# Reordered prologue and first block of the gated-recurrent and MoE kernel: router transposes, weight turns, routing steps and scalar-engine work interleaved, with the router operand moved to another buffer

A Trainium2 kernel in raw Bass, reviewed for correctness before it was run.

## The reference

~~~python
import numpy as np
import jax
import jax.numpy as jnp
def _softmax(x, axis=-1):
    return jax.nn.softmax(x, axis=axis)
def _gelu(x):
    return jax.nn.gelu(x, approximate=True)
def _silu(x):
    return jax.nn.silu(x)
def _sigmoid(x):
    return jax.nn.sigmoid(x)
def _layernorm(x, axis=-1, eps=1e-05):
    m = jnp.mean(x, axis=axis, keepdims=True)
    v = jnp.var(x, axis=axis, keepdims=True)
    return (x - m) / jnp.sqrt(v + eps)
def _scatter_add(tgt, idx, src, axis=0):
    return tgt.at[idx].add(src)
def _segment_sum(src, seg, n):
    return jax.ops.segment_sum(src, seg, n)
kernel_name = 'mk_recurrent_d1_jaxref_r8_cecce7'
def setup_inputs(seed: int=0):
    np.random.seed(seed)
    _w = jnp.asarray
    def _L0_attn_setup():
        import jax, jax.numpy as jnp
        import numpy as np
        HIDDEN = 128
        EXPAND = 2
        D_REC = HIDDEN * EXPAND
        INTER = 512
        B, T = (4, 512)
        def _rmsnorm(x, w, eps=1e-06):
            var = jnp.mean(x * x, axis=-1, keepdims=True)
            return x * jax.lax.rsqrt(var + eps) * w
        def _hawk_scan(x_in, a):
            xs = jnp.moveaxis(x_in, 1, 0)
            As = jnp.moveaxis(a, 1, 0)
            def step(state, inp):
                a_t, x_t = inp
                new = a_t * state + jnp.sqrt(1.0 - a_t * a_t + 1e-08) * x_t
                return (new, new)
            init = jnp.zeros(x_in.shape[::2], dtype=x_in.dtype)
            _, ys = jax.lax.scan(step, init, (As, xs))
            return jnp.moveaxis(ys, 0, 1)
        key = jax.random.key(seed)
        ks = jax.random.split(key, 11)
        s = lambda fan: 1.0 / np.sqrt(fan)
        return {'x': jax.random.normal(ks[0], (B, T, HIDDEN), dtype=jnp.float32), 'ln1_w': jnp.ones((HIDDEN,), dtype=jnp.float32), 'ln2_w': jnp.ones((HIDDEN,), dtype=jnp.float32), 'w_in': jax.random.normal(ks[1], (D_REC, HIDDEN), dtype=jnp.float32) * s(HIDDEN), 'w_gate': jax.random.normal(ks[2], (D_REC, HIDDEN), dtype=jnp.float32) * s(HIDDEN), 'a_param': jax.random.normal(ks[3], (D_REC,), dtype=jnp.float32) * 0.1, 'w_a': jax.random.normal(ks[4], (D_REC, D_REC), dtype=jnp.float32) * s(D_REC), 'w_out': jax.random.normal(ks[5], (HIDDEN, D_REC), dtype=jnp.float32) * s(D_REC), 'w_mlp_gate': jax.random.normal(ks[6], (INTER, HIDDEN), dtype=jnp.float32) * s(HIDDEN), 'w_mlp_up': jax.random.normal(ks[7], (INTER, HIDDEN), dtype=jnp.float32) * s(HIDDEN), 'w_mlp_down': jax.random.normal(ks[8], (HIDDEN, INTER), dtype=jnp.float32) * s(INTER)}
    _L0_attn_in = _L0_attn_setup()
    def _L0_ffn_setup():
        import jax, jax.numpy as jnp
        import numpy as np
        B, S = (4, 64)
        H = 128
        I = 352
        E = 8
        K = 2
        IS = 176
        key = jax.random.key(seed)
        ks = jax.random.split(key, 8)
        def init(k, shape, fan_in):
            return (jax.random.normal(k, shape, jnp.float32) / np.sqrt(fan_in)).astype(jnp.float32)
        return {'hidden_states': jax.random.normal(ks[0], (B, S, H), jnp.float32), 'gate_w': init(ks[1], (H, E), H), 'Wg': init(ks[2], (E, H, I), H), 'Wu': init(ks[3], (E, H, I), H), 'Wd': init(ks[4], (E, I, H), I), 'Sg': init(ks[5], (H, IS), H), 'Su': init(ks[6], (H, IS), H), 'Sd': init(ks[7], (IS, H), IS)}
    _L0_ffn_in = _L0_ffn_setup()
    _d = {'L0_attn_x': _L0_attn_in['x'], 'L0_attn_ln1_w': _L0_attn_in['ln1_w'], 'L0_attn_ln2_w': _L0_attn_in['ln2_w'], 'L0_attn_w_in': _L0_attn_in['w_in'], 'L0_attn_w_gate': _L0_attn_in['w_gate'], 'L0_attn_a_param': _L0_attn_in['a_param'], 'L0_attn_w_a': _L0_attn_in['w_a'], 'L0_attn_w_out': _L0_attn_in['w_out'], 'L0_attn_w_mlp_gate': _L0_attn_in['w_mlp_gate'], 'L0_attn_w_mlp_up': _L0_attn_in['w_mlp_up'], 'L0_attn_w_mlp_down': _L0_attn_in['w_mlp_down'], 'L0_ffn_gate_w': _L0_ffn_in['gate_w'], 'L0_ffn_Wg': _L0_ffn_in['Wg'], 'L0_ffn_Wu': _L0_ffn_in['Wu'], 'L0_ffn_Wd': _L0_ffn_in['Wd'], 'L0_ffn_Sg': _L0_ffn_in['Sg'], 'L0_ffn_Su': _L0_ffn_in['Su'], 'L0_ffn_Sd': _L0_ffn_in['Sd']}
    _x0 = _d['L0_attn_x']
    _d['L0_attn_x'] = jax.random.normal(jax.random.fold_in(jax.random.key(seed), 1), (4, 1024, 128), dtype=_x0.dtype)
    del _x0
    return _d
def reference(L0_attn_x, L0_attn_ln1_w, L0_attn_ln2_w, L0_attn_w_in, L0_attn_w_gate, L0_attn_a_param, L0_attn_w_a, L0_attn_w_out, L0_attn_w_mlp_gate, L0_attn_w_mlp_up, L0_attn_w_mlp_down, L0_ffn_gate_w, L0_ffn_Wg, L0_ffn_Wu, L0_ffn_Wd, L0_ffn_Sg, L0_ffn_Su, L0_ffn_Sd):
    def _L0_attn_ref(x, ln1_w, ln2_w, w_in, w_gate, a_param, w_a, w_out, w_mlp_gate, w_mlp_up, w_mlp_down):
        import jax, jax.numpy as jnp
        import numpy as np
        HIDDEN = 128
        EXPAND = 2
        D_REC = HIDDEN * EXPAND
        INTER = 512
        B, T = (4, 512)
        def _rmsnorm(x, w, eps=1e-06):
            var = jnp.mean(x * x, axis=-1, keepdims=True)
            return x * jax.lax.rsqrt(var + eps) * w
        def _hawk_scan(x_in, a):
            xs = jnp.moveaxis(x_in, 1, 0)
            As = jnp.moveaxis(a, 1, 0)
            def step(state, inp):
                a_t, x_t = inp
                new = a_t * state + jnp.sqrt(1.0 - a_t * a_t + 1e-08) * x_t
                return (new, new)
            init = jnp.zeros(x_in.shape[::2], dtype=x_in.dtype)
            _, ys = jax.lax.scan(step, init, (As, xs))
            return jnp.moveaxis(ys, 0, 1)
        h = _rmsnorm(x, ln1_w)
        x_in = h @ w_in.T
        gate = jax.nn.sigmoid(h @ w_gate.T)
        a = jax.nn.sigmoid(a_param + x_in @ w_a.T)
        y = gate * _hawk_scan(x_in, a)
        x = x + y @ w_out.T
        h2 = _rmsnorm(x, ln2_w)
        mlp = jax.nn.silu(h2 @ w_mlp_gate.T) * (h2 @ w_mlp_up.T) @ w_mlp_down.T
        return x + mlp
    def _L0_ffn_ref(hidden_states, gate_w, Wg, Wu, Wd, Sg, Su, Sd):
        import jax, jax.numpy as jnp
        import numpy as np
        B, S = (4, 64)
        H = 128
        I = 352
        E = 8
        K = 2
        IS = 176
        b, s, h = hidden_states.shape
        x = hidden_states.reshape(-1, h)
        T = x.shape[0]
        logits = x @ gate_w
        top_v, top_i = jax.lax.top_k(logits, K)
        top_p = jax.nn.softmax(top_v, axis=-1)
        combine = jnp.zeros((T, E), x.dtype).at[jnp.arange(T)[:, None], top_i].add(top_p)
        g = jnp.einsum('th,ehi->tei', x, Wg)
        u = jnp.einsum('th,ehi->tei', x, Wu)
        d = jnp.einsum('tei,eih->teh', jax.nn.silu(g) * u, Wd)
        expert_out = jnp.einsum('te,teh->th', combine, d)
        shared = jax.nn.silu(x @ Sg) * (x @ Su) @ Sd
        return (expert_out + shared).reshape(b, s, h)
    x = L0_attn_x
    xn = _layernorm(x, axis=-1)
    s = _L0_attn_ref(xn, L0_attn_ln1_w, L0_attn_ln2_w, L0_attn_w_in, L0_attn_w_gate, L0_attn_a_param, L0_attn_w_a, L0_attn_w_out, L0_attn_w_mlp_gate, L0_attn_w_mlp_up, L0_attn_w_mlp_down)
    g = _silu(_L0_ffn_ref(xn, L0_ffn_gate_w, L0_ffn_Wg, L0_ffn_Wu, L0_ffn_Wd, L0_ffn_Sg, L0_ffn_Su, L0_ffn_Sd))
    x = x + s * g
    return x
_drawn_inputs = setup_inputs
def setup_inputs(seed=0):
    import zlib
    import numpy as np
    out = dict(_drawn_inputs(seed))
    spreads = {'L0_attn_ln1_w': (1.0, 0.2), 'L0_attn_ln2_w': (1.0, 0.2)}
    factors = {'L0_attn_a_param': 8.0}
    for name, (base, spread) in spreads.items():
        noise = np.random.default_rng([zlib.crc32(name.encode()), seed]).standard_normal(out[name].shape)
        drawn = base * np.exp(spread * noise) if base else spread * noise
        out[name] = jnp.asarray(drawn.astype(out[name].dtype))
    for name, factor in factors.items():
        out[name] = (out[name] * factor).astype(out[name].dtype)
    return out
~~~

## The kernel before

This version passed the check below.

Parts that the change does not touch are left out, as marked.

~~~python
from contextlib import ExitStack
import concourse.bass as bass
from concourse import mybir
F32 = mybir.dt.float32
F32R = mybir.dt.float32r
I32 = mybir.dt.int32
ALU = mybir.AluOpType
ACT = mybir.ActivationFunctionType
AX = mybir.AxisListType
P = 128
def gated_recurrent_moe_kernel(
    nc: bass.Bass,
    x: bass.AP,
    ln1_w: bass.AP,
    ln2_w: bass.AP,
    w_in: bass.AP,
    w_gate: bass.AP,
    a_param: bass.AP,
    w_a: bass.AP,
    w_out: bass.AP,
    w_mlp_gate: bass.AP,
    w_mlp_up: bass.AP,
# ... lines 23 to 31 left out
):
    BATCH, T, H = x.shape
    REC = w_in.shape[0]
    INTER = w_mlp_gate.shape[0]
    E, _, I = Wg.shape
    IS = Sg.shape[1]
    TOK = BATCH * T
    NT = TOK // P
    BT = 4
    BLK = BT * P
    NB = TOK // BLK
    RC = REC // P
    IC = INTER // P
    EC = -(-I // P)
    SC = -(-IS // P)
    TILES = 2 * TOK // P + E - 1
    SLOTS = TILES * P
    QT = NT // 4
    HALF = NB // 2
    BIG = 3.0e38
    ZW = 2 * EC * P
    ROOM = 2 * NT * E + TILES * E + NT * (P + 6)
# ... lines 54 to 56 left out
    slots = nc.dram_tensor("slots", (SLOTS, P), F32, kind="Internal").ap()
    moved = nc.dram_tensor("moved", (SLOTS, P), F32, kind="Internal").ap()
    with ExitStack() as ctx:
        def sb(name, shape, dt=F32):
            return ctx.enter_context(nc.sbuf_tensor(name, shape, dt))
        def sem(name):
            return ctx.enter_context(nc.semaphore(name))
        pair = [ctx.enter_context(nc.psum_tensor(f"pair{i}", [P, 2, 512], F32)) for i in range(3)]
        turned = ctx.enter_context(nc.psum_tensor("turned", [P, 512], F32))
        bytok = ctx.enter_context(nc.psum_tensor("bytok", [P, 512], F32))
# ... lines 67 to 77 left out
        NREC = 3 * RC
# ... lines 79 to 133 left out
        s_tok = results[:, 0 : NT * P].rearrange("p (t d) -> p t d", d=P)
        shared = results[:, NT * P :].rearrange("p (t d) -> p t d", d=P)
        raw_up = results[:, 2 * NT * P - E * 2 * I :].rearrange("p (e i) -> p e i", e=E)
        ssq = sb("ssq", [P, BT])
        rms2 = sb("rms2", [P, BT])
        r2 = sb("r2", [P, BT])
        h2_tok = sb("h2_tok", [P, BT, P])
        squares = h2_tok
        h2_hi = sb("h2_hi", [P, BLK], F32R)
        h2_lo = sb("h2_lo", [P, BLK], F32R)
        xT = (decay[:, 0, :], decay[:, 1, :])
        x_tile = sh_act[:, :, :].rearrange("p a b -> p (a b)")[:, 0 : 4 * P].rearrange("p (k d) -> p k d", d=P)
        xe_hi = part_hi[:, 0 : 2 * P].rearrange("p (k d) -> p k d", d=P)
        xe_lo = part_lo[:, 0 : 2 * P].rearrange("p (k d) -> p k d", d=P)
        actT = rec_room[:, 0 : 2 * EC * P].rearrange("p (k d) -> p k d", k=2)
        silu_e = rec_room[:, 2 * RC * BLK : 2 * RC * BLK + 2 * I].rearrange("p (k d) -> p k d", k=2)
        y_tile = state[:, :, :].rearrange("p a b -> p (a b)")[:, 0 : 4 * P].rearrange("p (k d) -> p k d", d=P)
        act_e = sb("act_e", [P, 2, EC * P])
        zeros = act_e[:, :, :].rearrange("p a b -> p (a b)")
        got = [
# ... lines 154 to 303 left out
        GROUPS = [(0, 2 * RC), (2 * RC, NREC), (NREC, NREC + IC), (NREC + IC, NREC + 2 * IC)]
        PAIRS = 3 + SC + IC
# ... lines 306 to 308 left out
        def _(sp):
# ... lines 310 to 326 left out
            load_quarter(3)
            sp.dma_start(raw_out[:, :], w_out).then_inc(out_loaded, 16)
            sp.dma_start(raw_down[:, :], w_mlp_down).then_inc(out_loaded, 16)
            sp.dma_start(raw_mlp[:, 0:IC, :], w_mlp_gate.rearrange("(c p) h -> p c h", p=P)).then_inc(mlp_loaded, 16)
            sp.dma_start(raw_mlp[:, IC:, :], w_mlp_up.rearrange("(c p) h -> p c h", p=P)).then_inc(mlp_loaded, 16)
            sp.wait_ge(pads_ready, 3)
            sp.dma_start(raw_shared[:, 0, 0:IS], Sg).then_inc(shared_loaded, 16)
# ... lines 334 to 345 left out
            for c in range(0, SLOTS, ZW):
                n = min(ZW, SLOTS - c)
                sp.dma_start(flat[:, c : c + n], zeros[:, 0:n]).then_inc(zeroed, 16)
            sp.wait_ge(experts_known, 1)
            sp.dma_start(x_back[:, :, :], xt).then_inc(x_again, 16)
# ... lines 351 to 379 left out
            with sp.Fori(0, NB) as f:
                store(f)
            sp.wait_ge(out_stored, 16 * NB)
        @block.gpsimd
        def _(pool):
            pool.memset(zeros[:, :], 0.0).then_inc(zeros_ready, 1)
            pool.memset(ident[:, :], 0.0).then_inc(const_step, 1)
            pool.memset(ones[:, :], 1.0).then_inc(const_step, 1)
            pool.memset(below[:, :], 1.0).then_inc(const_step, 1)
            pool.memset(rank_of[:, :, :], 0.0).then_inc(const_step, 1)
            pool.memset(raw_shared[:, :, IS:], 0.0).then_inc(pads_ready, 1)
# ... lines 391 to 393 left out
            pool.affine_select(
                out=ident[:, :], in_=ident[:, :], compare_op=ALU.not_equal, fill=1.0, base=0,
                pattern=[[-1, P]], channel_multiplier=1,
            ).then_inc(consts_ready, 1)
            pool.affine_select(
                out=below[:, :], in_=below[:, :], compare_op=ALU.is_gt, fill=0.0, base=0,
                pattern=[[1, P]], channel_multiplier=-1,
            ).then_inc(consts_ready, 1)
            pool.iota(rank_of[:, :, :], pattern=[[0, NT], [-1, E]], base=E, channel_multiplier=0,
                      allow_small_or_imprecise_dtypes=True).then_inc(consts_ready, 1)
            pool.iota(tile_no[:, :, :], pattern=[[1, TILES], [0, E]], base=0, channel_multiplier=0,
                      allow_small_or_imprecise_dtypes=True).then_inc(consts_ready, 1)
            pool.memset(restart[:, :, :], 1.0).then_inc(const_step, 1)
            pool.memset(keep[:, :], 0.0).then_inc(const_step, 1)
            pool.wait_ge(const_step, 6)
            pool.memset(restart[:, :, 0:1], 0.0).then_inc(consts_ready, 1)
            pool.memset(keep[:, 1 : NB : 2], 1.0).then_inc(consts_ready, 1)
            def weight_lo(n):
                c0, c1 = GROUPS[n]
                pool.wait_ge(w_hi_done, n + 1)
                pool.tensor_tensor(w_lo[:, c0:c1, :], scaled[:, c0:c1, :], w_hi[:, c0:c1, :].bitcast(F32),
                                   ALU.subtract).then_inc(w_lo_done, 1)
            def up_weight_lo(e):
                pool.wait_ge(up_hi_done, e + 1)
                pool.tensor_tensor(up_lo[:, e, :], raw_up[:, e, :], up_hi[:, e, :].bitcast(F32), ALU.subtract).then_inc(up_lo_done, 1)
            weight_lo(0)
            weight_lo(1)
            for e in range(4):
                up_weight_lo(e)
            pool.wait_ge(shared_split, 1)
            pool.tensor_tensor(sh_lo[:, :, :], raw_shared[:, :, :], sh_hi[:, :, :].bitcast(F32),
                               ALU.subtract).then_inc(shared_split, 1)
            weight_lo(2)
            weight_lo(3)
            for e in range(4, E):
                up_weight_lo(e)
            pool.wait_ge(zeroed, 16 * -(-SLOTS // ZW))
            pool.wait_ge(slots_known, 1)
            pool.wait_ge(xn_done, NB)
            for t in range(NT):
                for c in range(2):
                    pool.indirect_dma_start(
                        slots, bass.IndirectOffsetOnAxis(ap=slot_i[:, c, t : t + 1], axis=0), xn[:, t, :], None
                    ).then_inc(scattered, 16)
            for k in range(4):
# ... lines 439 to 465 left out
        def _(pe):
# ... lines 467 to 470 left out
            banks = [pair[0][:, 0, :], pair[0][:, 1, :], pair[1][:, 0, :], pair[1][:, 1, :]]
            def turn_weights(bank, tiles):
                for c, tile in enumerate(tiles):
                    last = pe.transpose(bank[:, c * P : (c + 1) * P], tile, ident[:, :])
                return last
            def columns(ap, count):
                return [ap[:, c * P : (c + 1) * P] for c in range(count)]
            pe.wait_ge(consts_ready, 1)
            pe.wait_ge(rec_loaded, 16 * 3)
            turn_weights(turned, [raw_a[:, c, j * P : (j + 1) * P] for j in range(RC) for c in range(RC)]).then_inc(
                waT_done, 1
            )
            turn_weights(banks[0], [raw_rec[:, c, :] for c in range(2 * RC)]).then_inc(wT_done, 1)
            pe.wait_ge(waT_taken, 1)
            for j in range(RC):
                last = pe.matmul(banks[3][:, 0:REC], raw_rec[:, j, :], wa_t[:, j, :], start=(j == 0), stop=(j == RC - 1))
            last.then_inc(wT_done, 1)
            router_banks = (bytok, pair[2][:, 0, :])
            logits_ps = pair[2][:, 1, 0 : NT * E].rearrange("p (t e) -> p t e", e=E)
# ... lines 490 to 496 left out
            def logits(b):
                pe.wait_ge(router_xT_taken, b + 1)
                for k in range(BT):
                    last = pe.matmul(logits_ps[:, b * BT + k, :], xT[b % 2][:, k * P : (k + 1) * P],
                                     raw_router[:, :], start=True, stop=True)
                last.then_inc(logits_done, 1)
            def turn_h(b):
                pe.wait_ge(h_done, b + 1)
                for k in range(BT):
                    last = pe.transpose(turned[:, k * P : (k + 1) * P], h_tok[:, k, :], ident[:, :])
                last.then_inc(hT_done, 1)
            def rec_pair(n, b=None):
                first_chunk = (2 * RC, 0, RC)[n]
                if b is not None:
# ... lines 511 to 529 left out
            def shared_up(b, ahead):
                pe.wait_ge(xT_lo_done, b + 1)
                for c in range(SC):
                    pe.wait_ge((t_decay_done, x_in_done)[c], b + 1 + min(ahead, 1))
                    for g in range(2):
                        last = split_product(pair[c][:, g, :], sh_hi[:, g, c * P : (c + 1) * P],
# ... lines 536 to 565 left out
            def mlp_down(b, alone=False):
# ... lines 567 to 570 left out
                    pe.wait_ge(mlp_act_done, b * IC + IC)
                for j in range(IC):
                    if alone:
                        pe.wait_ge(mlp_act_done, b * IC + j + 1)
                    for k in range(BT):
                        last = pe.matmul(bytok[:, k * P : (k + 1) * P], mlp_act[:, j, k * P : (k + 1) * P],
                                         wdown_t[:, j, :], start=(j == 0 and k == 0), stop=(j == IC - 1),
                                         skip_group_check=True)
                last.then_inc(mlp_out_done, 1)
            def run_block(b, ahead=2, before=1):
                project(b)
                after = b if before else None
                if ahead:
                    pe.wait_ge(hT_lo_done, b + 2)
                    rec_pair(0, after)
                    rec_pair(1, after)
                turn_block_x(b)
                if ahead:
                    rec_pair(2, after)
                if not before:
                    pe.wait_ge(shared_split, 2)
                    pe.wait_ge(w_lo_done, 4)
                shared_up(b, ahead)
                if before:
                    mlp_down(b - 1)
                turn_h2(b)
                shared_down(b)
                mlp_up(b, ahead)
            turn_h(0)
            turn_x(0)
            turn_x(1)
            pe.wait_ge(w_lo_done, 2)
            pe.wait_ge(hT_lo_done, 1)
            rec_pair(0)
            rec_pair(1)
            for b in range(NB):
                logits(b)
                if b + 2 < NB:
                    turn_x(b + 2)
            turn_h(1)
            pe.wait_ge(logits_taken, 1)
            rec_pair(2)
            pe.wait_ge(out_loaded, 32)
            pe.wait_ge(mlp_loaded, 32)
            pe.wait_ge(t_decay_done, 1)
            turn_weights(banks[0], columns(raw_out, RC)).then_inc(wT_done, 1)
            turn_weights(banks[1], columns(raw_down, IC)).then_inc(wT_done, 1)
            pe.wait_ge(x_in_done, 1)
            turn_weights(banks[2], [raw_mlp[:, c, :] for c in range(IC)]).then_inc(wT_done, 1)
            turn_weights(banks[3], [raw_mlp[:, IC + c, :] for c in range(IC)]).then_inc(wT_done, 1)
            every = chosen[:, :, :].rearrange("p e t -> p (e t)")
            pe.wait_ge(chosen_done, 1)
            pe.matmul(bytok[:, 0 : E * NT], below[:, :], every, start=True, stop=True)
            pe.matmul(bytok[:, E * NT : 2 * E * NT], ones[:, :], every, start=True, stop=True).then_inc(ranks_done, 1)
            pe.wait_ge(ranks_taken, 1)
            pe.wait_ge(wT_taken, 4)
            pe.wait_ge(scaled_done, 2)
            run_block(0, before=0)
            with pe.Fori(1, HALF) as b:
                run_block(b)
            def e_turn(i, j):
                pe.wait_ge(tile_loaded[j % 4], i * 16 + (j // 4 + 1) * 16)
                pe.transpose(turned[:, 0:P], x_tile[:, j % 4, :], ident[:, :]).then_inc(eT_done, 1)
            expert_regs = [pe.alloc_register(f"expert{k}") for k in range(4)]
            hi_flat = up_hi[:, :, :].rearrange("p e i -> p (e i)")
            lo_flat = up_lo[:, :, :].rearrange("p e i -> p (e i)")
            wd_flat = wd_sb[:, :, :].rearrange("p e i -> p (e i)")
            def e_up(i, j, turn_next=True):
                pe.reg_load(expert_regs[j % 4], expert_i[0:1, bass.ds(i * 4 + j, 1)])
                e = pe.snap(expert_regs[j % 4], min_val=0, max_val=E - 1)
# ... lines 641 to 695 left out
        def _(act):
# ... lines 697 to 700 left out
            def root_of_mean_square(n):
                act.wait_ge(msq_done, n + 1)
                half = slice(n * NT // 2, (n + 1) * NT // 2)
                act.activation(rms1[:, half], msq[:, half], ACT.Sqrt, bias=tiny[:, 1:2]).then_inc(rms1_done, 1)
            def take(dst, src, scale=1.0):
                return act.activation(dst.rearrange("p a b -> p (a b)"), src, ACT.Copy, scale=scale)
            def take_x(b):
                act.wait_ge(router_xT_done, b + 1)
                if b >= 2:
                    act.wait_ge(logits_done, b - 1)
                act.activation(xT[b % 2], (bytok[:, :], pair[2][:, 0, :])[b % 2], ACT.Copy).then_inc(router_xT_taken, 1)
            def h_hi(b):
                act.wait_ge(hT_done, b + 1)
                act.activation(hT_hi[:, :], turned[:, :], ACT.Copy).then_inc(hT_hi_done, 1)
            def weight_hi(n):
                c0, c1 = GROUPS[n]
                act.activation(w_hi[:, c0:c1, :], scaled[:, c0:c1, :], ACT.Copy).then_inc(w_hi_done, 1)
            def up_weight_hi(e):
                act.activation(up_hi[:, e, :], raw_up[:, e, :], ACT.Copy).then_inc(up_hi_done, 1)
            act.wait_ge(waT_done, 1)
            take(wa_t[:, :, :], turned[:, :]).then_inc(waT_taken, 1)
            act.wait_ge(wT_done, 1)
            act.wait_ge(small_loaded, 16 * (3 + RC))
            take(scaled[:, 0 : 2 * RC, :], pair[0][:, 0, :], ln1[:, 0:1]).then_inc(wT_taken, 1)
            act.wait_ge(tiny_ready, 3)
            root_of_variance(0)
            act.wait_ge(wT_taken, 1)
            weight_hi(0)
            act.wait_ge(wT_done, 2)
            take(scaled[:, 2 * RC : NREC, :], pair[1][:, 1, 0:REC], ln1[:, 0:1]).then_inc(wT_taken, 1)
            root_of_mean_square(0)
            act.wait_ge(wT_taken, 2)
            weight_hi(1)
            root_of_variance(1)
            h_hi(0)
            take_x(0)
            root_of_mean_square(1)
            take_x(1)
            for b in range(2, NB):
                take_x(b)
            def rec_decay(b, q):
                act.wait_ge(pair_done, q + 1)
                for c in range(RC):
                    last = act.activation(t_decay[:, c, :], pair[0][:, c, :], ACT.Tanh, bias=ap_half[:, c : c + 1],
                                          scale=0.5)
                last.then_inc(t_decay_done, 1)
            def rec_square(b):
                act.wait_ge(decay_done, b + 1)
                act.activation(square[:, :, :], decay[:, :, :], ACT.Square).then_inc(square_done, 1)
            def rec_x_in(q):
                act.wait_ge(pair_done, q + 2)
                act.activation(x_in[:, :, :], pair[1][:, :, :], ACT.Copy).then_inc(x_in_done, 1)
            def rec_gate(q):
                act.wait_ge(pair_done, q + 3)
                act.activation(t_gate[:, :, :], pair[2][:, :, :], ACT.Tanh, scale=0.5).then_inc(t_gate_done, 1)
            def rec_root(b):
                act.wait_ge(rest_done, b + 1)
# ... lines 758 to 766 left out
            def block_x_hi(b):
                act.wait_ge(xT_done, b + 1)
                act.activation(part_hi[:, :], turned[:, :], ACT.Copy).then_inc(xT_hi_done, 1)
            def take_silu(b, n, q):
                act.wait_ge(pair_done, q + 1)
                if n >= 2 + SC:
                    act.wait_ge(mlp_act_done, b * IC + (n - 2 - SC + 1))
                elif n >= 2:
                    act.wait_ge(sh_act_done, b * SC + (n - 2 + 1))
                act.activation(silu_b[:, n % 2, :], pair[n % 3][:, 0, :], ACT.Silu).then_inc(silu_done, 1)
            def run_block(b, ahead=2):
                q = b * PAIRS + 3
                mid_squares(b)
                if ahead:
                    rec_decay(b + 1, q)
                block_x_hi(b)
                if ahead:
                    rec_x_in(q)
                    rec_square(b + 1)
                    rec_gate(q)
                mid_root(b)
                if ahead:
                    rec_root(b + 1)
                for n in range(SC):
                    take_silu(b, n, q + 3 * min(ahead, 1) + n)
                act.wait_ge(h2T_done, b + 1)
                act.activation(h2_hi[:, :], turned[:, :], ACT.Copy).then_inc(h2_hi_done, 1)
                act.wait_ge(sh_out_done, b + 1)
                if isinstance(b, int) and b == 0:
                    act.wait_ge(up_lo_done, E)
                act.activation(shared[:, bass.ds(b * BT, BT), :].rearrange("p t d -> p (t d)"), bytok[:, :],
                               ACT.Copy).then_inc(shared_done, 1)
                for n in range(SC, SC + IC):
                    take_silu(b, n, q + 3 * min(ahead, 1) + n)
                    if n == SC + 1 and ahead > 1:
                        h_hi(b + 2)
            def silu_final(f):
                act.wait_ge(summed, f + 1)
                rows = got[1][:, bass.ds(f * BT, BT), :]
                act.activation(rows, rows, ACT.Silu).then_inc(silu_f_done, 1)
            act.wait_ge(ap_half_done, 1)
            act.wait_ge(up_loaded, 32)
            up_weight_hi(0)
            up_weight_hi(1)
            rec_decay(0, 0)
            rec_x_in(0)
            up_weight_hi(2)
            rec_square(0)
            act.wait_ge(wT_done, 4)
            take(wout_t[:, :, :], pair[0][:, 0, 0:REC], 0.5).then_inc(wT_taken, 1)
            take(wdown_t[:, :, :], pair[0][:, 1, :]).then_inc(wT_taken, 1)
            rec_gate(0)
            rec_root(0)
            h_hi(1)
            up_weight_hi(3)
            act.wait_ge(wT_done, 6)
            take(scaled[:, NREC : NREC + IC, :], pair[1][:, 0, :], ln2[:, 0:1]).then_inc(scaled_done, 1)
            take(scaled[:, NREC + IC :, :], pair[1][:, 1, :], ln2[:, 0:1]).then_inc(scaled_done, 1)
            act.wait_ge(shared_loaded, 64)
            act.activation(sh_hi[:, :, :], raw_shared[:, :, :], ACT.Copy).then_inc(shared_split, 1)
            act.wait_ge(scaled_done, 2)
            weight_hi(2)
            weight_hi(3)
            act.wait_ge(gap_done, 1)
            act.activation(egap[:, :], gap[:, :], ACT.Exp).then_inc(egap_done, 1)
            for e in range(4, E):
                up_weight_hi(e)
            run_block(0)
            with act.Fori(1, HALF) as b:
                run_block(b)
            def e_hi(i, j):
                act.wait_ge(eT_done, i * 4 + (j + 1))
                act.activation(xe_hi[:, j % 2, :], turned[:, 0:P], ACT.Copy).then_inc(e_hi_done, 1)
            def e_silu(i, j):
                act.wait_ge(e_up_done, i * 4 + (j + 1))
                if not (isinstance(i, int) and i * 4 + j < 2):
                    act.wait_ge(e_act_done, i * 4 + j)
                act.activation(silu_e[:, j % 2, :], pair[j % 2][:, 0, 0:I], ACT.Silu).then_inc(e_silu_done, 1)
            def e_copy(i, j):
                act.wait_ge(e_actT_done, i * 4 + (j + 1))
                act.activation(actT[:, j % 2, :], pair[2][:, 0, 0 : EC * P], ACT.Copy).then_inc(e_copy_done, 1)
            e_hi(0, 0)
            e_hi(0, 1)
# ... lines 850 to 881 left out
        def _(dve):
            def flat(ap):
                return ap.rearrange("p a b -> p (a b)")
            def each(ap):
# ... lines 886 to 906 left out
            def h_scales(n):
                half = slice(n * NT // 2, (n + 1) * NT // 2)
                dve.wait_ge(rms1_done, n + 1)
                dve.reciprocal(r1[:, half], rms1[:, half]).then_inc(r1_done, 1)
            def normalise(b):
                for t in range(b * BT, (b + 1) * BT):
                    last = dve.tensor_scalar(xn[:, t, :], x_sb[:, t, :], mv[:, t, 0:1], rstd[:, t : t + 1],
                                             ALU.subtract, ALU.mult)
                last.then_inc(xn_done, 1)
            def x_lo(b):
                dve.wait_ge(xT_hi_done, b + 1)
                dve.tensor_tensor(part_lo[:, :], turned[:, :], part_hi[:, :].bitcast(F32), ALU.subtract).then_inc(
                    xT_lo_done, 1
                )
            def make_h(b):
# ... lines 922 to 924 left out
                last.then_inc(h_done, 1)
            def h_lo(b):
                dve.wait_ge(hT_hi_done, b + 1)
                dve.tensor_tensor(hT_lo[:, :], turned[:, :], hT_hi[:, :].bitcast(F32), ALU.subtract).then_inc(
                    hT_lo_done, 1
                )
            def make_decay(b):
                dve.wait_ge(t_decay_done, b + 1)
                dve.tensor_scalar(decay[:, :, :], t_decay[:, :, :], 0.5, 0.5, ALU.mult, ALU.add).then_inc(decay_done, 1)
            def make_rest(b):
                dve.wait_ge(square_done, b + 1)
                dve.tensor_scalar(rest[:, :, :], square[:, :, :], -1.0, 1.0, ALU.mult, ALU.add).then_inc(rest_done, 1)
            def make_feed(b):
                dve.wait_ge(x_in_done, b + 1)
                dve.wait_ge(root_done, b + 1)
                dve.tensor_tensor(feed[:, :, :], root[:, :, :], x_in[:, :, :], ALU.mult).then_inc(feed_done, 1)
# ... lines 941 to 946 left out
            def make_y(b):
# ... lines 948 to 951 left out
                dve.scalar_tensor_tensor(out=flat(y[:, :, :]), in0=flat(t_gate[:, :, :]), scalar=1.0,
                                         in1=flat(state[:, :, :]), op0=ALU.add, op1=ALU.mult).then_inc(y_done, 1)
            def tokens(ap, b):
                return ap[:, bass.ds(b * BT, BT), :].rearrange("p t d -> p (t d)")
            def middle(b):
                dve.wait_ge(proj_done, b + 1)
                dve.tensor_tensor(tokens(s_tok, b), bytok[:, :], tokens(xn, b), ALU.add).then_inc(mid_done, 1)
            def make_h2(b):
                dve.wait_ge(rms2_done, b + 1)
# ... lines 961 to 965 left out
            def make_h2_lo(b):
                dve.wait_ge(h2_hi_done, b + 1)
                dve.tensor_tensor(h2_lo[:, :], turned[:, :], h2_hi[:, :].bitcast(F32), ALU.subtract).then_inc(
                    h2_lo_done, 1
                )
            def shared_act(b, c):
                dve.wait_ge(silu_done, b * (SC + IC) + (c + 1))
                dve.tensor_tensor(sh_act[:, c, :], silu_b[:, c % 2, :], pair[c][:, 1, :], ALU.mult).then_inc(
                    sh_act_done, 1
                )
            def mlp_product(b, j):
                n = SC + j
                dve.wait_ge(silu_done, b * (SC + IC) + (n + 1))
                dve.tensor_tensor(mlp_act[:, j, :], silu_b[:, n % 2, :], pair[n % 3][:, 1, :], ALU.mult).then_inc(
                    mlp_act_done, 1
                )
            def make_s(b):
                dve.wait_ge(mlp_out_done, b + 1)
                dve.tensor_tensor(tokens(s_tok, b), bytok[:, :], tokens(s_tok, b), ALU.add).then_inc(s_done, 1)
            step = [0]
            def done(ins):
                step[0] += 1
                ins.then_inc(route_step, 1)
                dve.wait_ge(route_step, step[0])
            def best_of(values, top, one_hot):
# ... lines 991 to 994 left out
                done(dve.tensor_tensor(one_hot, scratch[:, :, :], each(best[:, :]), ALU.is_equal))
            def choose_first():
                dve.tensor_copy(flat(logit[:, :, :]), pair[2][:, 1, 0 : NT * E]).then_inc(logits_taken, 1)
                dve.wait_ge(logits_taken, 1)
                best_of(logit[:, :, :], m1[:, :], first[:, :, :])
                done(dve.scalar_tensor_tensor(out=logit[:, :, :], in0=first[:, :, :], scalar=-BIG, in1=logit[:, :, :],
                                              op0=ALU.mult, op1=ALU.add))
            def choose_second():
                best_of(logit[:, :, :], m2[:, :], second[:, :, :])
                dve.tensor_tensor(chosen[:, :, :].rearrange("p e t -> p t e"), first[:, :, :], second[:, :, :],
                                  ALU.add).then_inc(chosen_done, 1)
                dve.tensor_tensor(gap[:, :], m2[:, :], m1[:, :], ALU.subtract).then_inc(gap_done, 1)
            def shares():
                dve.wait_ge(egap_done, 1)
                done(dve.tensor_scalar(esum[:, :], egap[:, :], 1.0, None, ALU.add))
                done(dve.reciprocal(p1[:, :], esum[:, :]))
                done(dve.tensor_tensor(p2[:, :], egap[:, :], p1[:, :], ALU.mult))
            def place():
                done(dve.tensor_reduce(total[:, :], count[:, :, :], AX.X, ALU.add))
                done(dve.tensor_scalar(total_i[:, :], total[:, :], float(P - 1), None, ALU.add))
                done(dve.tensor_scalar(tiles_i[:, :], total_i[:, :], 7, None, ALU.logical_shift_right))
                done(dve.tensor_copy(tiles[:, :], tiles_i[:, :]))
                done(dve.tensor_tensor_scan(tiles_to[:, :], ones[:, 0:E], tiles[:, :], 0.0, ALU.mult, ALU.add))
                done(dve.tensor_tensor(tiles_from[:, :], tiles_to[:, :], tiles[:, :], ALU.subtract))
                done(dve.tensor_scalar(steps[:, :, 0], tiles_from[:, :], float(P), None, ALU.mult))
                done(dve.tensor_copy(steps[:, :, 1:], count[:, :, 0 : NT - 1]))
                done(dve.tensor_tensor_scan(flat(offset[:, :, :]), flat(restart[:, :, :]), flat(steps[:, :, :]), 0.0,
                                            ALU.mult, ALU.add))
                done(dve.tensor_tensor(slot[:, :, :], offset[:, :, :], ranks[:, :, :], ALU.add))
# ... lines 1024 to 1030 left out
                done(dve.tensor_reduce(expert_f[:, :], passed[:, :, :], AX.X, ALU.add))
                dve.tensor_scalar(expert_i[:, :], expert_f[:, :], float(E - 1), None, ALU.min).then_inc(
                    experts_known, 1
                )
# ... lines 1035 to 1038 left out
                    at = bass.ds(f * BT + t, 1)
                    dve.scalar_tensor_tensor(out=got[0][:, at, :], in0=got[0][:, at, :], scalar=p1[:, at],
                                             in1=shared[:, at, :], op0=ALU.mult, op1=ALU.add).then_inc(half_done, 1)
                for t in range(BT):
                    at = bass.ds(f * BT + t, 1)
                    dve.wait_ge(half_done, f * BT + (t + 1))
                    last = dve.scalar_tensor_tensor(out=got[1][:, at, :], in0=got[1][:, at, :], scalar=p2[:, at],
                                                    in1=got[0][:, at, :], op0=ALU.mult, op1=ALU.add)
                last.then_inc(summed, 1)
            def run_block(b, ahead=2, before=1, between=None, sums=()):
                dve.tensor_copy(h_tok[:, :, :], xn[:, bass.ds(b * BT, BT), :]).then_inc(x_tok_done, 1)
                middle(b)
                if between:
                    between()
                if ahead:
                    make_decay(b + 1)
                x_lo(b)
                if ahead:
                    make_rest(b + 1)
                for f in sums[:1]:
                    add_experts(f)
                make_h2(b)
                if ahead:
                    make_feed(b + 1)
                for c in range(SC):
                    shared_act(b, c)
                if before:
                    make_s(b - 1)
                if ahead:
                    scan(b + 1)
                make_h2_lo(b)
                mlp_product(b, 0)
                if ahead > 1:
                    make_h(b + 2)
                if ahead:
                    make_y(b + 1)
                mlp_product(b, 1)
                if ahead > 1:
                    h_lo(b + 2)
                for f in sums[1:]:
                    add_experts(f)
                for j in range(2, IC):
                    mlp_product(b, j)
            dve.memset(carry[:, :], 0.0).then_inc(carry_done, 1)
            dve.engine_nop().then_inc(s_done, 1)
            dve.engine_nop().then_inc(e_out_done, 3)
            dve.engine_nop().then_inc(e_act_done, 1)
            dve.engine_nop().then_inc(e_copy_done, 2)
            for n in range(3):
                statistics(n)
# ... lines 1089 to 1092 left out
            dve.wait_ge(xn_done, 1)
            make_h(0)
            statistics(3)
            normalise(1)
            scales(1)
            h_lo(0)
            dve.wait_ge(small_loaded, 16 * (3 + RC))
            dve.tensor_scalar(ap_half[:, :], ap_sb[:, :], 0.5, None, ALU.mult).then_inc(ap_half_done, 1)
            h_scales(1)
            for b in range(2, NB):
                normalise(b)
            make_h(1)
            dve.wait_ge(logits_done, NB)
            dve.wait_ge(consts_ready, 6)
            choose_first()
            make_decay(0)
            choose_second()
            make_rest(0)
            h_lo(1)
            make_feed(0)
            scan(0)
            dve.wait_ge(ranks_done, 1)
            dve.tensor_copy(flat(ranked[:, :, :]), bytok[:, :]).then_inc(ranks_taken, 1)
            make_y(0)
            dve.wait_ge(ranks_taken, 1)
            run_block(0, before=0, between=place)
            with dve.Fori(1, HALF) as b:
                run_block(b)
            def e_lo(i, j):
                dve.wait_ge(e_hi_done, i * 4 + (j + 1))
                dve.tensor_tensor(xe_lo[:, j % 2, :], turned[:, 0:P], xe_hi[:, j % 2, :].bitcast(F32),
                                  ALU.subtract).then_inc(e_lo_done, 1)
            def e_act(i, j):
                dve.wait_ge(e_silu_done, i * 4 + (j + 1))
                if not (isinstance(i, int) and i * 4 + j < 2):
                    dve.wait_ge(e_actT_done, i * 4 + (j - 1))
                dve.tensor_tensor(act_e[:, j % 2, 0:I], silu_e[:, j % 2, :], pair[j % 2][:, 1, 0:I],
                                  ALU.mult).then_inc(e_act_done, 1)
            def e_out(i, j):
                dve.wait_ge(e_down_done, i * 4 + (j + 1))
                if not (isinstance(i, int) and i * 4 + j < 4):
                    dve.wait_ge(tile_stored[j % 4], i * 16 + (j // 4) * 16)
                dve.tensor_copy(y_tile[:, j % 4, :], pair[2][:, 1, 0:P]).then_inc(e_out_done, 1)
            e_lo(0, 0)
            e_lo(0, 1)
# ... lines 1138 to 1180 left out
_INS = [
# ... lines 1182 to 1185 left out
_OUTS = [((4, 1024, 128), "float32")]
def kernel(**inputs):
# ... lines 1188 to 1193 left out
    for name in _INS:
        a = _np.ascontiguousarray(inputs[name])
        arrays[f"in_{name}_dram"] = a
        args.append(nc.dram_tensor(f"in_{name}_dram", a.shape, _mybir.dt.from_np(a.dtype), kind="ExternalInput").ap())
    for i, (shape, dtype) in enumerate(_OUTS):
        dt = _mybir.dt.from_np(_np.dtype(dtype))
        args.append(nc.dram_tensor(f"out_{i}_dram", shape, dt, kind="ExternalOutput").ap())
# ... lines 1201 to 1205 left out
~~~

## The change

The change shortens the serial stretch before the block loop. Router operand tiles move from `decay` into an idle part of `results`, so the first block's decay, square, rest, feed and scan can start while the router still runs. The output and MLP weight turns go between the `logits` steps. The second expert choice and the rank matmuls go into block 0, and the placement moves later in it, with the ranks made in `turned`. Scalar-engine copies and weight splits are spread through the waits that remain.

~~~diff
--- before.py
+++ after.py
@@ -140,9 +140,9 @@
         h2_tok = sb("h2_tok", [P, BT, P])
         squares = h2_tok
         h2_hi = sb("h2_hi", [P, BLK], F32R)
         h2_lo = sb("h2_lo", [P, BLK], F32R)
-        xT = (decay[:, 0, :], decay[:, 1, :])
+        xT = (results[:, 3 * BLK : 4 * BLK], results[:, 4 * BLK : 5 * BLK])
         x_tile = sh_act[:, :, :].rearrange("p a b -> p (a b)")[:, 0 : 4 * P].rearrange("p (k d) -> p k d", d=P)
         xe_hi = part_hi[:, 0 : 2 * P].rearrange("p (k d) -> p k d", d=P)
         xe_lo = part_lo[:, 0 : 2 * P].rearrange("p (k d) -> p k d", d=P)
         actT = rec_room[:, 0 : 2 * EC * P].rearrange("p (k d) -> p k d", k=2)
@@ -417,16 +417,16 @@
                 pool.wait_ge(up_hi_done, e + 1)
                 pool.tensor_tensor(up_lo[:, e, :], raw_up[:, e, :], up_hi[:, e, :].bitcast(F32), ALU.subtract).then_inc(up_lo_done, 1)
             weight_lo(0)
             weight_lo(1)
-            for e in range(4):
+            for e in range(2):
                 up_weight_lo(e)
             pool.wait_ge(shared_split, 1)
             pool.tensor_tensor(sh_lo[:, :, :], raw_shared[:, :, :], sh_hi[:, :, :].bitcast(F32),
                                ALU.subtract).then_inc(shared_split, 1)
             weight_lo(2)
             weight_lo(3)
-            for e in range(4, E):
+            for e in range(2, E):
                 up_weight_lo(e)
             pool.wait_ge(zeroed, 16 * -(-SLOTS // ZW))
             pool.wait_ge(slots_known, 1)
             pool.wait_ge(xn_done, NB)
@@ -576,24 +576,36 @@
                         last = pe.matmul(bytok[:, k * P : (k + 1) * P], mlp_act[:, j, k * P : (k + 1) * P],
                                          wdown_t[:, j, :], start=(j == 0 and k == 0), stop=(j == IC - 1),
                                          skip_group_check=True)
                 last.then_inc(mlp_out_done, 1)
+            def rank_tokens():
+                every = chosen[:, :, :].rearrange("p e t -> p (e t)")
+                pe.wait_ge(chosen_done, 1)
+                pe.wait_ge(xT_lo_done, 1)
+                pe.matmul(turned[:, 0 : E * NT], below[:, :], every, start=True, stop=True)
+                pe.matmul(turned[:, E * NT :], ones[:, :], every, start=True, stop=True).then_inc(ranks_done, 1)
             def run_block(b, ahead=2, before=1):
                 project(b)
                 after = b if before else None
+                if not before:
+                    pe.wait_ge(wT_taken, 4)
+                    pe.wait_ge(scaled_done, 2)
                 if ahead:
                     pe.wait_ge(hT_lo_done, b + 2)
                     rec_pair(0, after)
                     rec_pair(1, after)
                 turn_block_x(b)
                 if ahead:
                     rec_pair(2, after)
                 if not before:
+                    rank_tokens()
                     pe.wait_ge(shared_split, 2)
                     pe.wait_ge(w_lo_done, 4)
                 shared_up(b, ahead)
                 if before:
                     mlp_down(b - 1)
+                else:
+                    pe.wait_ge(ranks_taken, 1)
                 turn_h2(b)
                 shared_down(b)
                 mlp_up(b, ahead)
             turn_h(0)
@@ -606,26 +618,22 @@
             for b in range(NB):
                 logits(b)
                 if b + 2 < NB:
                     turn_x(b + 2)
+                if b == 3:
+                    pe.wait_ge(out_loaded, 32)
+                    pe.wait_ge(t_decay_done, 1)
+                    turn_weights(banks[0], columns(raw_out, RC)).then_inc(wT_done, 1)
+                    turn_weights(banks[1], columns(raw_down, IC)).then_inc(wT_done, 1)
+                if b == 5:
+                    pe.wait_ge(mlp_loaded, 32)
+                    pe.wait_ge(x_in_done, 1)
+                    turn_weights(banks[2], [raw_mlp[:, c, :] for c in range(IC)]).then_inc(wT_done, 1)
+                    turn_weights(banks[3], [raw_mlp[:, IC + c, :] for c in range(IC)]).then_inc(wT_done, 1)
             turn_h(1)
             pe.wait_ge(logits_taken, 1)
             rec_pair(2)
-            pe.wait_ge(out_loaded, 32)
-            pe.wait_ge(mlp_loaded, 32)
-            pe.wait_ge(t_decay_done, 1)
-            turn_weights(banks[0], columns(raw_out, RC)).then_inc(wT_done, 1)
-            turn_weights(banks[1], columns(raw_down, IC)).then_inc(wT_done, 1)
-            pe.wait_ge(x_in_done, 1)
-            turn_weights(banks[2], [raw_mlp[:, c, :] for c in range(IC)]).then_inc(wT_done, 1)
-            turn_weights(banks[3], [raw_mlp[:, IC + c, :] for c in range(IC)]).then_inc(wT_done, 1)
-            every = chosen[:, :, :].rearrange("p e t -> p (e t)")
-            pe.wait_ge(chosen_done, 1)
-            pe.matmul(bytok[:, 0 : E * NT], below[:, :], every, start=True, stop=True)
-            pe.matmul(bytok[:, E * NT : 2 * E * NT], ones[:, :], every, start=True, stop=True).then_inc(ranks_done, 1)
-            pe.wait_ge(ranks_taken, 1)
-            pe.wait_ge(wT_taken, 4)
-            pe.wait_ge(scaled_done, 2)
+            pe.wait_ge(wT_taken, 3)
             run_block(0, before=0)
             with pe.Fori(1, HALF) as b:
                 run_block(b)
             def e_turn(i, j):
@@ -735,10 +743,8 @@
             h_hi(0)
             take_x(0)
             root_of_mean_square(1)
             take_x(1)
-            for b in range(2, NB):
-                take_x(b)
             def rec_decay(b, q):
                 act.wait_ge(pair_done, q + 1)
                 for c in range(RC):
                     last = act.activation(t_decay[:, c, :], pair[0][:, c, :], ACT.Tanh, bias=ap_half[:, c : c + 1],
@@ -773,18 +779,22 @@
                     act.wait_ge(mlp_act_done, b * IC + (n - 2 - SC + 1))
                 elif n >= 2:
                     act.wait_ge(sh_act_done, b * SC + (n - 2 + 1))
                 act.activation(silu_b[:, n % 2, :], pair[n % 3][:, 0, :], ACT.Silu).then_inc(silu_done, 1)
-            def run_block(b, ahead=2):
+            def run_block(b, ahead=2, first=0):
                 q = b * PAIRS + 3
                 mid_squares(b)
                 if ahead:
                     rec_decay(b + 1, q)
+                if first:
+                    rest_of_weights()
                 block_x_hi(b)
                 if ahead:
                     rec_x_in(q)
                     rec_square(b + 1)
                     rec_gate(q)
+                if first:
+                    experts_gap()
                 mid_root(b)
                 if ahead:
                     rec_root(b + 1)
                 for n in range(SC):
@@ -803,36 +813,42 @@
             def silu_final(f):
                 act.wait_ge(summed, f + 1)
                 rows = got[1][:, bass.ds(f * BT, BT), :]
                 act.activation(rows, rows, ACT.Silu).then_inc(silu_f_done, 1)
+            take_x(2)
             act.wait_ge(ap_half_done, 1)
+            rec_decay(0, 0)
+            take_x(3)
+            rec_x_in(0)
+            take_x(4)
+            rec_square(0)
+            take_x(5)
             act.wait_ge(up_loaded, 32)
             up_weight_hi(0)
+            take_x(6)
             up_weight_hi(1)
-            rec_decay(0, 0)
-            rec_x_in(0)
-            up_weight_hi(2)
-            rec_square(0)
+            take_x(7)
             act.wait_ge(wT_done, 4)
             take(wout_t[:, :, :], pair[0][:, 0, 0:REC], 0.5).then_inc(wT_taken, 1)
-            take(wdown_t[:, :, :], pair[0][:, 1, :]).then_inc(wT_taken, 1)
-            rec_gate(0)
             rec_root(0)
             h_hi(1)
-            up_weight_hi(3)
+            rec_gate(0)
+            take(wdown_t[:, :, :], pair[0][:, 1, :]).then_inc(wT_taken, 1)
             act.wait_ge(wT_done, 6)
             take(scaled[:, NREC : NREC + IC, :], pair[1][:, 0, :], ln2[:, 0:1]).then_inc(scaled_done, 1)
             take(scaled[:, NREC + IC :, :], pair[1][:, 1, :], ln2[:, 0:1]).then_inc(scaled_done, 1)
             act.wait_ge(shared_loaded, 64)
             act.activation(sh_hi[:, :, :], raw_shared[:, :, :], ACT.Copy).then_inc(shared_split, 1)
-            act.wait_ge(scaled_done, 2)
-            weight_hi(2)
-            weight_hi(3)
-            act.wait_ge(gap_done, 1)
-            act.activation(egap[:, :], gap[:, :], ACT.Exp).then_inc(egap_done, 1)
-            for e in range(4, E):
-                up_weight_hi(e)
-            run_block(0)
+            def rest_of_weights():
+                act.wait_ge(scaled_done, 2)
+                weight_hi(2)
+                weight_hi(3)
+                for e in range(2, E):
+                    up_weight_hi(e)
+            def experts_gap():
+                act.wait_ge(gap_done, 1)
+                act.activation(egap[:, :], gap[:, :], ACT.Exp).then_inc(egap_done, 1)
+            run_block(0, first=1)
             with act.Fori(1, HALF) as b:
                 run_block(b)
             def e_hi(i, j):
                 act.wait_ge(eT_done, i * 4 + (j + 1))
@@ -1008,8 +1024,12 @@
                 dve.wait_ge(egap_done, 1)
                 done(dve.tensor_scalar(esum[:, :], egap[:, :], 1.0, None, ALU.add))
                 done(dve.reciprocal(p1[:, :], esum[:, :]))
                 done(dve.tensor_tensor(p2[:, :], egap[:, :], p1[:, :], ALU.mult))
+            def take_ranks():
+                dve.wait_ge(ranks_done, 1)
+                done(dve.tensor_copy(flat(ranked[:, :, :]), turned[:, :]))
+                dve.engine_nop().then_inc(ranks_taken, 1)
             def place():
                 done(dve.tensor_reduce(total[:, :], count[:, :, :], AX.X, ALU.add))
                 done(dve.tensor_scalar(total_i[:, :], total[:, :], float(P - 1), None, ALU.add))
                 done(dve.tensor_scalar(tiles_i[:, :], total_i[:, :], 7, None, ALU.logical_shift_right))
@@ -1044,18 +1064,20 @@
                     dve.wait_ge(half_done, f * BT + (t + 1))
                     last = dve.scalar_tensor_tensor(out=got[1][:, at, :], in0=got[1][:, at, :], scalar=p2[:, at],
                                                     in1=got[0][:, at, :], op0=ALU.mult, op1=ALU.add)
                 last.then_inc(summed, 1)
-            def run_block(b, ahead=2, before=1, between=None, sums=()):
+            def run_block(b, ahead=2, before=1, steps=None, sums=()):
                 dve.tensor_copy(h_tok[:, :, :], xn[:, bass.ds(b * BT, BT), :]).then_inc(x_tok_done, 1)
                 middle(b)
-                if between:
-                    between()
+                if steps:
+                    steps[0]()
                 if ahead:
                     make_decay(b + 1)
                 x_lo(b)
                 if ahead:
                     make_rest(b + 1)
+                if steps:
+                    steps[1]()
                 for f in sums[:1]:
                     add_experts(f)
                 make_h2(b)
                 if ahead:
@@ -1067,8 +1089,10 @@
                 if ahead:
                     scan(b + 1)
                 make_h2_lo(b)
                 mlp_product(b, 0)
+                if steps:
+                    steps[2]()
                 if ahead > 1:
                     make_h(b + 2)
                 if ahead:
                     make_y(b + 1)
@@ -1098,25 +1122,25 @@
             h_lo(0)
             dve.wait_ge(small_loaded, 16 * (3 + RC))
             dve.tensor_scalar(ap_half[:, :], ap_sb[:, :], 0.5, None, ALU.mult).then_inc(ap_half_done, 1)
             h_scales(1)
-            for b in range(2, NB):
-                normalise(b)
+            normalise(2)
+            normalise(3)
+            make_decay(0)
+            normalise(4)
+            normalise(5)
+            make_rest(0)
+            normalise(6)
+            normalise(7)
             make_h(1)
-            dve.wait_ge(logits_done, NB)
-            dve.wait_ge(consts_ready, 6)
-            choose_first()
-            make_decay(0)
-            choose_second()
-            make_rest(0)
-            h_lo(1)
             make_feed(0)
             scan(0)
-            dve.wait_ge(ranks_done, 1)
-            dve.tensor_copy(flat(ranked[:, :, :]), bytok[:, :]).then_inc(ranks_taken, 1)
+            dve.wait_ge(consts_ready, 6)
+            dve.wait_ge(logits_done, NB)
+            choose_first()
+            h_lo(1)
             make_y(0)
-            dve.wait_ge(ranks_taken, 1)
-            run_block(0, before=0, between=place)
+            run_block(0, before=0, steps=[choose_second, take_ranks, place])
             with dve.Fori(1, HALF) as b:
                 run_block(b)
             def e_lo(i, j):
                 dve.wait_ge(e_hi_done, i * 4 + (j + 1))
~~~

## The check

The check is the build for the chip, then a run in the instruction-level simulator with its race detector on. The run must end, and the outputs must be finite and agree with the reference within bounds. The ways it can end:

A. it passes
B. a data race: two accesses to the same memory (SBUF, PSUM or DRAM) that nothing orders, a PSUM bank conflict among them
C. a semaphore race: a wait that different increments can meet, or an increment or clear that is not ordered with a wait and can change what the wait sees
D. deadlock or hang: instructions wait on each other for ever, whether the build finds the cycle, the simulator stops, or the run times out
E. NaN or inf turns up in an output or on the way
F. wrong values: finite, but they differ from the reference by more than the check allows
G. a read of memory that was never written or still holds another tile's data, or an access out of bounds
H. the build refuses the kernel: no space, an operand or instruction that the hardware rules do not allow, or a check of the builder such as low-precision accumulation
I. the chip stops the program with an error

## The review, before the run

**`hT_hi` and `hT_lo` in the prologue (least trust).** Each is one buffer. `h_hi(b)` writes all of `hT_hi[:, :]` after only `act.wait_ge(hT_done, b + 1)`. `h_lo(b)` writes all of `hT_lo[:, :]` after `hT_hi_done`. The readers on PE are the `rec_pair` products. Their body is left out, but the gate pair must multiply by this block's h.

The PE order is `turn_h(1)`, `pe.wait_ge(logits_taken, 1)`, `rec_pair(2)`. That `rec_pair(2)` is block 0's gate and still needs block 0's operand. `hT_done` reaches 2 at `turn_h(1)`, before those reads.

In the old ACT order, `rec_gate(0)` came before `h_hi(1)`. Its wait `pair_done >= 0 + 3` proved that `rec_pair(2)` had finished. The new order is `rec_root(0)`, `h_hi(1)`, `rec_gate(0)`, so that proof now comes after the write.

The other waits ahead of `h_hi(1)` do not replace it:
- `wT_done` 4 comes from the turns inside the logits loop.
- `rest_done` 1 comes from DVE's `make_rest(0)`.
- `hT_done` 2 comes from `turn_h(1)`.

None follows the third recurrence pair, so ACT's write of `hT_hi` and PE's read of it are unordered.

Timing makes this the likely order, not a rare one. PE sits at `logits_taken` while DVE runs `make_feed(0)`, `scan(0)` and `choose_first`. ACT can overwrite `hT_hi` as soon as `turn_h(1)` ends. Block 0's gate would then use block 1's high part.

`h_lo(1)` has the same hole. DVE issues it after `choose_first`, whose first copy releases PE into `rec_pair(2)`, and it waits only on `hT_hi_done` 2. The loop body does not show this: `h_hi(b + 2)` comes late in the block, after silus that need later PE pairs.

**New `xT` place.** Columns 1536 to 2560 of `results` end where `raw_up` starts (8192 − 5632 = 2560). They are `s_tok` blocks 3 and 4, first written by `middle(3)`, after DVE's `logits_done` 8. Reuse within `xT` is held by `logits_done >= b - 1`. Aliases in the omitted lines cannot be excluded.

**Weight turns.** Banks 0 and 1 wait `t_decay_done` 1, and banks 2 and 3 wait `x_in_done` 1. `wT_done` reaches 4, then 6, matching the ACT waits. `wT_taken` 3 covers `wout_t` before `project(0)`. `wT_taken` 4 and `scaled_done` 2 come before block 1's `rec_pair` reuses `pair[0]` and `pair[1]`. Safe.

**Ranks in `turned`.** `rank_tokens` waits `xT_lo_done` 1, after both readers of the block's x. `turn_h2` waits `ranks_taken`, sent after the copy out. The two matmuls fill disjoint halves of 256 columns and each is a single start/stop product. Safe.

**`pair[2]`.** `logits_taken` frees the logits bank. `logits(7)` waits `router_xT_taken` 8, which frees the other bank. Safe.

**Deadlock.** `take_x(2)` needs `normalise(2)`. `make_decay(0)` follows `normalise(3)`. `rec_square(0)` sits after `take_x(4)`, and `make_rest(0)` after `normalise(5)`. `take_x(6)` and `take_x(7)` need `normalise(6)` and `normalise(7)`, which follow `make_rest(0)`. `root_done` comes before `scan(0)`. No cycle found.

**Pool and ACT split order.** Both now take up-weights 0 and 1, then shared, groups 2 and 3, then experts 2 to 7. The `up_hi_done`, `w_hi_done` and `shared_split` counts agree.

**Routing in block 0.** `chosen_done` and `gap_done` come before PE's rank wait and ACT's `experts_gap`. The parameter `steps` shadows the tensor only inside `run_block`, and `place` keeps the tensor. Safe.

**Numerics, shapes and build.** No arithmetic changes. `turned[:, E * NT :]` is 256 columns and matches `ranked`.

A: 4%, B: 86%, C: 1%, D: 3%, E: 0.5%, F: 4%, G: 0.5%, H: 0.5%, I: 0.5%

Forecast: B

## The result

The version failed with a data race.

~~~text
RaceCondition: Single-core race (core 0)
READ(hT_hi) without proper synchronization with prior op WRITE(hT_hi) which is Activation instruction #27, but this READ is only synchronized with Activation instructions through #26.
Prior Instruction I-2246 : ACT Activation wait:S[hT_done]>=2 out=[dt.float32r@hT_hi_set:[[512, 128], [1, 512]]] in=[dt.float32@turned_set:[[512, 128], [1, 512]], 0, 1, 0] func=ActivationFunctionType.Copy  update:S[hT_hi_done]++1
Current Instruction I-881 :  PE Matmult wait:S[logits_taken]>=1 out=[dt.float32@pair2_set:[[1024, 128], [1, 512]]] in=[dt.float32r@hT_hi_set:[[512, 128], [1, 512]], dt.float32r@w_hi_set+256:[[1792, 128], [1, 128]]] start_tensor_calc=True stop_tensor_calc=False tile_size=(128, 128) tile_position=(0, 0) 
~~~

## The repair

A later version passed the same check. Against the failing version:

~~~diff
--- before.py
+++ after.py
@@ -623,21 +623,21 @@
                     pe.wait_ge(out_loaded, 32)
                     pe.wait_ge(t_decay_done, 1)
                     turn_weights(banks[0], columns(raw_out, RC)).then_inc(wT_done, 1)
                     turn_weights(banks[1], columns(raw_down, IC)).then_inc(wT_done, 1)
                 if b == 5:
                     pe.wait_ge(mlp_loaded, 32)
                     pe.wait_ge(x_in_done, 1)
                     turn_weights(banks[2], [raw_mlp[:, c, :] for c in range(IC)]).then_inc(wT_done, 1)
                     turn_weights(banks[3], [raw_mlp[:, IC + c, :] for c in range(IC)]).then_inc(wT_done, 1)
-            turn_h(1)
             pe.wait_ge(logits_taken, 1)
             rec_pair(2)
+            turn_h(1)
             pe.wait_ge(wT_taken, 3)
             run_block(0, before=0)
             with pe.Fori(1, HALF) as b:
                 run_block(b)
             def e_turn(i, j):
                 pe.wait_ge(tile_loaded[j % 4], i * 16 + (j // 4 + 1) * 16)
                 pe.transpose(turned[:, 0:P], x_tile[:, j % 4, :], ident[:, :]).then_inc(eT_done, 1)
             expert_regs = [pe.alloc_register(f"expert{k}") for k in range(4)]
             hi_flat = up_hi[:, :, :].rearrange("p e i -> p (e i)")
@@ -824,20 +824,20 @@
             take_x(5)
             act.wait_ge(up_loaded, 32)
             up_weight_hi(0)
             take_x(6)
             up_weight_hi(1)
             take_x(7)
             act.wait_ge(wT_done, 4)
             take(wout_t[:, :, :], pair[0][:, 0, 0:REC], 0.5).then_inc(wT_taken, 1)
             rec_root(0)
+            rec_gate(0)
             h_hi(1)
-            rec_gate(0)
             take(wdown_t[:, :, :], pair[0][:, 1, :]).then_inc(wT_taken, 1)
             act.wait_ge(wT_done, 6)
             take(scaled[:, NREC : NREC + IC, :], pair[1][:, 0, :], ln2[:, 0:1]).then_inc(scaled_done, 1)
             take(scaled[:, NREC + IC :, :], pair[1][:, 1, :], ln2[:, 0:1]).then_inc(scaled_done, 1)
             act.wait_ge(shared_loaded, 64)
             act.activation(sh_hi[:, :, :], raw_shared[:, :, :], ACT.Copy).then_inc(shared_split, 1)
             def rest_of_weights():
                 act.wait_ge(scaled_done, 2)
                 weight_hi(2)
@@ -1131,20 +1131,20 @@
             make_rest(0)
             normalise(6)
             normalise(7)
             make_h(1)
             make_feed(0)
             scan(0)
             dve.wait_ge(consts_ready, 6)
             dve.wait_ge(logits_done, NB)
             choose_first()
+            make_y(0)
             h_lo(1)
-            make_y(0)
             run_block(0, before=0, steps=[choose_second, take_ranks, place])
             with dve.Fori(1, HALF) as b:
                 run_block(b)
             def e_lo(i, j):
                 dve.wait_ge(e_hi_done, i * 4 + (j + 1))
                 dve.tensor_tensor(xe_lo[:, j % 2, :], turned[:, 0:P], xe_hi[:, j % 2, :].bitcast(F32),
                                   ALU.subtract).then_inc(e_lo_done, 1)
             def e_act(i, j):
                 dve.wait_ge(e_silu_done, i * 4 + (j + 1))
~~~

## Which parts matter

Each of these was run through the same check:

- only the part of the repair at lines 632 to 635 (from `turn_h(1)`) of the failing version: passed the check
- only the part of the repair at lines 833 to 834 (from `h_hi(1)`) of the failing version: passed the check
- only the part of the repair at lines 1140 to 1141 (from `h_lo(1)`) of the failing version: failed with a data race, as before

## Why

**The fault.** `hT_hi` is one buffer. On PE, block 0's gate product, the third recurrence pair, still reads block 0's contents after block 1 has been transposed:

- `turn_h(1)`
- `pe.wait_ge(logits_taken, 1)`
- `rec_pair(2)`

On ACT, `h_hi(1)` overwrites the whole buffer after only `act.wait_ge(hT_done, b + 1)`, that is, `hT_done` at 2. `turn_h(1)` supplies that count before `rec_pair(2)` begins, so this wait says nothing about the gate product.

The PE order is the same in the version that passed. There ACT ran `rec_gate(0)`, `rec_root(0)`, `h_hi(1)`. `rec_gate(0)` waits `act.wait_ge(pair_done, q + 3)` with q = 0, which only the third pair can complete. ACT runs in order, so the overwrite came after the read.

The change made the ACT order `rec_root(0)`, `h_hi(1)`, `rec_gate(0)`. The overwrite moved ahead of that wait.

A second protection went with the weight turns. In the version that passed, `act.wait_ge(wT_done, 4)` also stood ahead of `h_hi(1)`, and PE raised that count only after `rec_pair(2)`. With the turns inside the logits loop, the count of 4 comes before `rec_pair(2)` and proves nothing about it.

**The message.** The prior instruction waits `S[hT_done]>=2` and updates `S[hT_hi_done]`. In the code shown, only `h_hi(1)` does both. The reader is a PE matmul into `pair2_set` that waits `S[logits_taken]>=1`, which is the start of `rec_pair(2)`.

The phrase "through #26" fits one chain. `rec_root(0)` leads to `root_done` in `make_feed(0)`. DVE then runs `scan(0)` and `choose_first`, whose copy raises `logits_taken`, and PE waits on that. So PE is ordered after `rec_root(0)` but not after the next ACT instruction, `h_hi(1)`. The body of `rec_root` is partly left out, so the number 26 itself is not counted here.

In the simulated run the write came first. The gate of block 0 was about to read block 1's high part.

**The repair.** Two of its three parts each passed alone, and each is a real cure.

- On PE, `turn_h(1)` moves behind `rec_pair(2)`. `hT_done` then reaches 2 only after the gate matmuls in PE order, so `h_hi(1)` cannot start before they have read.
- On ACT, `rec_gate(0)` moves back in front of `h_hi(1)`. `pair_done` at 3 again precedes the overwrite. This swap of two lines is enough alone.

Either one also orders `h_lo(1)`, which waits for `hT_hi_done` at 2 and so follows `h_hi(1)`.

The third part, `make_y(0)` before `h_lo(1)` on DVE, failed alone with a data race as before. It moves only DVE work and leaves ACT's write of `hT_hi` where it was. It is not needed: both single-part versions passed with `h_lo(1)` still first.

The relocated `xT` and the ranks in `turned` play no part in the reported ordering. The moved weight turns did remove a protection, as said above, but neither they nor the new DVE steps had to be undone: all of these stand unchanged in the two single-part versions that passed.

**Not settled.** The same reasoning leaves `hT_lo` unprotected in the failing version, but the one message shown names only `hT_hi`, and the body of `rec_pair` is left out. How each part affects speed is not shown.

## On a chip

It would do harm: ACT could overwrite `hT_hi` while PE waits for `logits_taken`, and block 0's gate would be computed from block 1's high part, giving wrong values. This rests on the code and on the Trainium skill's page "Trainium Architecture — The Big Picture", which says the engines run in parallel and that unsynchronised access to the same memory is a real hazard. No chip run is shown.

## The review in hindsight

The review was right in both the letter and the place. The deciding step was to compare the old and new ACT orders and ask what the moved instruction had been protecting: "The new order is `rec_root(0)`, `h_hi(1)`, `rec_gate(0)`, so that proof now comes after the write."

It then went through three other waits ahead of `h_hi(1)`, on `wT_done`, `rest_done` and `hT_done`, and found that "None follows the third recurrence pair". That ruled out an indirect order through those three.

Its statement that timing makes the overwrite likely to come first agrees with the tool, which lists the ACT write as the prior operation.

Its second claim, that `h_lo(1)` has the same hole, follows from the code shown, but no run reported it. The review noted that the body of `rec_pair` is left out and inferred the operand; the message confirms that `hT_hi` is read there. The parts it called safe are unchanged in the versions that passed. One thing is missing: it saw that `wT_done` 4 now comes from inside the logits loop, but did not say that in the old version this wait was a second proof that `rec_pair(2)` had finished.

## What to carry to other kernels

When instructions on one engine are reordered, list what each moved wait proved for the instructions after it, not only for its own. Here `rec_gate(0)` waited for its own input, and that wait also protected a single buffer overwritten later on the same engine. When an increment moves on another engine, ask the same of the waits that count it: `wT_done` 4 used to follow the last read and no longer did. For a buffer with one copy, look for a wait in front of the overwrite that the last reader must satisfy; a wait for the new data to be ready says nothing about the old reader by itself, so check whether the increment it waits for is ordered after that read.
